# A change to a kernel

A Trainium2 kernel in Tile for eight cores. Each change is traced through the code before it is run; then its result is given, and at the end why.

## The inputs

From the reference program:

~~~python
kernel_name = 'mk_seq_postln_d2_jaxref_r4_c0d7a4'
~~~

The reference program's inputs, by name, type and shape, before any split over the cores:

~~~text
L0_attn_x: bfloat16 [4, 1024, 256]
L0_attn_Wq: bfloat16 [256, 256]
L0_attn_Wk: bfloat16 [256, 256]
L0_attn_Wv: bfloat16 [256, 256]
L0_attn_Wo: bfloat16 [256, 256]
L0_attn_Wg: bfloat16 [16, 256]
L0_attn_bg: bfloat16 [16]
L0_ffn_router_DE: bfloat16 [256, 8]
L0_ffn_w_in_shared_FD: bfloat16 [512, 256]
L0_ffn_w_out_shared_DF: bfloat16 [256, 512]
L0_ffn_w_swiglu_FD: bfloat16 [512, 256]
L0_ffn_w_in_eDF: bfloat16 [8, 256, 512]
L0_ffn_w_swiglu_eDF: bfloat16 [8, 256, 512]
L0_ffn_w_out_eFD: bfloat16 [8, 512, 256]
L1_attn_Wk: bfloat16 [256, 256]
L1_attn_bk: bfloat16 [256]
L1_attn_Wq: bfloat16 [256, 256]
L1_attn_bq: bfloat16 [256]
L1_attn_Wv: bfloat16 [256, 256]
L1_attn_bv: bfloat16 [256]
L1_attn_Wlr: bfloat16 [256, 1]
L1_attn_blr: bfloat16 [1]
L1_attn_W1: bfloat16 [256, 256]
L1_attn_b1: bfloat16 [256]
L1_attn_W2: bfloat16 [256, 256]
L1_attn_b2: bfloat16 [256]
L1_ffn_W1: bfloat16 [1024, 256]
L1_ffn_b1: bfloat16 [1024]
L1_ffn_W2: bfloat16 [256, 1024]
L1_ffn_b2: bfloat16 [256]
~~~

## The kernel

This version passes the check below. Parts that the changes do not touch are left out, as marked.

~~~python
import numpy as np
import ml_dtypes
import concourse.bass as bass
from concourse import mybir
BF = mybir.dt.bfloat16
F32 = mybir.dt.float32
AF = mybir.ActivationFunctionType
OP = mybir.AluOpType
AX = mybir.AxisListType
P = 128
def input_shard_spec():
    return {"L0_attn_x": (("core_a", "core_b"), None, None)}
def _consts():
    r = np.arange(P)
    ident = np.eye(P)
# ... lines 16 to 18 left out
    ones = np.ones((P, P))
# ... lines 20 to 23 left out
    same = (r[:, None] // 64 == r[None, :] // 64) * 1.0
# ... lines 25 to 28 left out
def kernel(tc, ins, outs):
    nc = tc.nc
    G = [list(range(8))]
    V, S, T, PL = nc.vector, nc.scalar, nc.tensor, nc.gpsimd
# ... lines 33 to 35 left out
    with ExitStack() as es:
        cp = es.enter_context(tc.sbuf_pool(name="cst", bufs=1))
        sb = es.enter_context(tc.sbuf_pool(name="sb", bufs=1))
        wk = es.enter_context(tc.sbuf_pool(name="wk", bufs=2))
# ... lines 40 to 43 left out
        s1p = ses.enter_context(tc.sbuf_pool(name="s1p", bufs=1))
        s1w = ses.enter_context(tc.sbuf_pool(name="s1w", bufs=2))
        pps = {t: es.enter_context(tc.tile_pool(name="ps" + t, bufs=n, space=bass.MemoryType.PSUM))
               for t, n in (("a", 3), ("b", 3), ("y", 2))}
        def psa(shape, dt=F32, tag="a"):
            return pps[tag].tile(shape, dt, tag=tag, name="ps_" + tag)
        def t_(name, shape, dt=BF, pool=None, tag=None):
            return (pool or sb).tile(shape, dt, name=name, tag=tag or name)
# ... lines 52 to 56 left out
        cc = ces.enter_context(tc.collective(replica_groups=G, shared_outs=[g2r[:], g1r[:], w2n[:], w1n[:]], sems=4))
# ... lines 58 to 64 left out
        def ldw(name, key, eng, pool=None):
            w = ins[key]
            n, d = w.shape
            tl = t_(name, [P, n // P, d], pool=pool)
            eng.dma_start(out=tl[:], in_=w[:, :].rearrange("(o p) d -> p o d", p=P))
            return tl
        def bcast_row(name, key, n, eng, dt=BF):
            tl = t_(name, [P, n], dt)
            src = ins[key]
            eng.dma_start(out=tl[:], in_=src[:].unsqueeze(0).broadcast_to([P, n]))
            return tl
        def col(name, key, n, eng):
            tl = t_(name, [P, n // P])
            eng.dma_start(out=tl[:], in_=ins[key][:].rearrange("(o p) -> p o", p=P))
            return tl
        xp = t_("xp", [P, 4, 256], pool=s1p)
        xo = t_("xo", [P, 4, 256], pool=s1p)
        nc.scalar.dma_start(out=cst[:], in_=cst_d[:, :])
        wg_n = t_("wg_n", [16, 256], pool=s1p)
        nc.gpsimd.dma_start(out=wg_n[:], in_=ins["L0_attn_Wg"][:, :])
        bg_b = bcast_row("bg_b", "L0_attn_bg", 16, nc.gpsimd)
        nc.sync.dma_start(out=xo[:], in_=x_in[0, bass.ds(half * 512, 512), :].rearrange("(t p) d -> p t d", p=P))
        wk_n = ldw("wk_n", "L0_attn_Wk", nc.scalar, s1p)
        wv_n = ldw("wv_n", "L0_attn_Wv", nc.scalar, s1p)
        wq_n = ldw("wq_n", "L0_attn_Wq", nc.sync, s1p)
        nc.scalar.preload_act_table_set("natural_log_exp_and_others")
        nc.sync.dma_start(out=xp[:], in_=x_in[0, 0:512, :].rearrange("(t p) d -> p t d", p=P))
        wo_n = ldw("wo_n", "L0_attn_Wo", nc.sync, s1p)
        rt = t_("rt", [P, 2, 8])
        nc.sync.dma_start(out=rt[:], in_=ins["L0_ffn_router_DE"][:, :].rearrange("(k p) e -> p k e", p=P))
        nc.sync.dma_start(out=flag[:], in_=flag_d[bass.ds(half, 1), :].rearrange("a p -> p a"))
        ident = cst[:, 0:P]
# ... lines 97 to 99 left out
        ones = cst[:, 4 * P:5 * P]
# ... lines 101 to 107 left out
        wsi_n = ldw("wsi_n", "L0_ffn_w_in_shared_FD", nc.sync, m2)
        wss_n = ldw("wss_n", "L0_ffn_w_swiglu_FD", nc.sync, m2)
        wso_n = ldw("wso_n", "L0_ffn_w_out_shared_DF", nc.sync, m2)
# ... lines 111 to 113 left out
        for e in range(8):
            nc.sync.dma_start(out=win[:, e], in_=ins["L0_ffn_w_in_eDF"][e].rearrange("(k p) f -> p k f", p=P))
            nc.sync.dma_start(out=wsw[:, e], in_=ins["L0_ffn_w_swiglu_eDF"][e].rearrange("(k p) f -> p k f", p=P))
            nc.sync.dma_start(out=wou[:, e], in_=ins["L0_ffn_w_out_eFD"][e].rearrange("(k p) d -> p k d", p=P))
        lwk = ldw("lwk", "L1_attn_Wk", nc.sync)
        lwv = t_("lwv", [P, 2, 257])
        nc.sync.dma_start(out=lwv[:, :, 0:256], in_=ins["L1_attn_Wv"][:, :].rearrange("(k p) d -> p k d", p=P))
        nc.sync.dma_start(out=lwv[:, :, 256:257], in_=ins["L1_attn_Wlr"][:, :].rearrange("(k p) d -> p k d", p=P))
        lw1 = ldw("lw1", "L1_attn_W1", nc.sync)
        lw2 = ldw("lw2", "L1_attn_W2", nc.sync)
        lwq = ldw("lwq", "L1_attn_Wq", nc.sync)
        bk_c = col("bk_c", "L1_attn_bk", 256, nc.gpsimd)
# ... lines 126 to 138 stand in the diff
        nc.sync.dma_start(out=lw1s[:], in_=ins["L1_attn_W1"][bass.ds(r0, 128), bass.ds(c0, 64)])
        nc.sync.dma_start(out=lw2s[:], in_=ins["L1_attn_W2"][bass.ds(r0, 128), bass.ds(c0, 64)])
        def transpose_w(dst, src, no, nk, evac, tag="a", scale=None):
            per = 8
            jobs = [(k, o) for k in range(nk) for o in range(no)]
            dflat = dst.rearrange("p k c -> p (k c)")
            for i in range(0, len(jobs), per):
                grp = jobs[i:i + per]
                ps = psa([P, 8 * P], BF, tag)
                for j, (k, o) in enumerate(grp):
                    T.transpose(ps[:, j * P:(j + 1) * P], src[:, o, k * P:(k + 1) * P], ident)
                n = len(grp) * P
                b = i * P
                evac(dflat[:, b:b + n], ps[:, 0:n])
        def ev_v(o, i):
            V.tensor_copy(o, i)
        def ev_s(o, i):
            S.copy(o, i)
        def phi2(dst, ps):
            n = ps.shape[-1]
            tmp = s1w.tile([P, n], BF, name="phA", tag="phA")
            rl = s1w.tile([P, n], BF, name="phB", tag="phB")
            S.activation(tmp[:], ps, AF.Exp)
            S.activation(rl[:], ps, AF.Relu)
            V.scalar_tensor_tensor(dst, tmp[:], 1.0, rl[:], OP.min, OP.add)
        def phi(dst, ps):
            n = ps.shape[-1]
            tmp = s1w.tile([P, n], BF, name="phA", tag="phA")
            S.activation(tmp[:], ps, AF.Exp)
            V.tensor_scalar(tmp[:], tmp[:], 1.0, None, OP.min)
            V.scalar_tensor_tensor(dst, ps, 1.0, tmp[:], OP.add, OP.max)
        mhalf = t_("mhalf", [P, 4], F32, pool=cp)
        PL.memset(mhalf[:], -0.5)
        def ln_stats(src, mv, rs):
            st = wk.tile([P, 6], F32, name="ln_st", tag="ln_st")
            V.bn_stats(st[:], src)
            V.bn_aggr(mv, st[:])
            V.tensor_scalar(rs, mv[:, 1:2], 1e-5, None, OP.add)
            PL.tensor_tensor(rs, rs, mhalf[:, 0:1], OP.pow)
        def layernorm(src, dst):
            mv = wk.tile([P, 2], F32, name="ln_mv", tag="ln_mv")
            rs = wk.tile([P, 1], F32, name="ln_rs", tag="ln_rs")
            ln_stats(src, mv[:], rs[:])
            V.tensor_scalar(dst, src, mv[:, 0:1], rs[:], OP.subtract, OP.mult)
        xr = t_("xr", [P, 2, 272], pool=s1p)
        V.memset(xr[:], 0.0)
        veo = [t_("veo%d" % c, [P, 2, 2, 288], pool=s1p) for c in range(4)]
        for c in range(4):
            V.memset(veo[c][:], 0.0)
        wkT = t_("wkT", [P, 2, 256], pool=s1p)
        wvT = t_("wvT", [P, 2, 256], pool=s1p)
# ... lines 190 to 195 left out
        ps = psa([P, 2, 16], BF)
# ... lines 197 to 224 left out
        ps = psa([P, 512], BF)
# ... lines 226 to 240 left out
        transpose_w(wvT[:], wv_n[:], 2, 2, ev_s)
        def par(ap):
            return ap.rearrange("p a c -> p (a c)")[:, 0:2 * 304 - 32].rearrange("p c -> p c")
        def vview(c, hl):
            f = veo[c][:, hl].rearrange("p a c -> p (a c)")
            o = []
            for b in range(2):
                s = f[:, b * 288:b * 288 + 256].rearrange("p (g x) -> p g x", x=32)
                o.append(s[:, :, b * 16:b * 16 + 16])
            return o
        for c in range(4):
# ... lines 252 to 254 left out
            pv = ps[:].rearrange("p (g x) -> p g x", x=32)
            hi, lo = vview(c, 0), vview(c, 1)
            for b in range(2):
                S.copy(hi[b], pv[:, :, b * 16:b * 16 + 16])
            for b in range(2):
                V.tensor_sub(lo[b], pv[:, :, b * 16:b * 16 + 16], hi[b])
        eqT = t_("eqT", [P, 2, 512], pool=s1p)
        qdT = t_("qdT", [P, 2, 512], pool=s1p)
        lgE = t_("lgE", [P, 64, 16], pool=s1p)
        S.copy(lgE[:], lgb[:, 4:8, :].rearrange("p a b -> p (a b)").unsqueeze(2).broadcast_to([P, 64, 16]))
# ... lines 265 to 271 left out
        for k in range(2):
            PL.tensor_copy(xr[:, k, k * P:(k + 1) * P], ident)
            PL.tensor_copy(xr[:, k, 256:264], rt[:, k, :])
        ps = psa([P, 4, 128], BF)
        for k in range(2):
            for o in range(2):
                T.transpose(ps[:, 2 * k + o, :], wo_n[:, o, k * P:(k + 1) * P], ident)
        S.copy(woT[:, :, 0:256], ps[:].rearrange("p (k o) c -> p k (o c)", k=2))
        ps = psa([P, 3, 8])
        for k in range(2):
            for o in range(2):
                T.matmul(ps[:, k, :], lhsT=wo_n[:, o, k * P:(k + 1) * P], rhs=rt[:, o, :], start=(o == 0), stop=(o == 1))
        for o in range(2):
            T.matmul(ps[:, 2, :], lhsT=ones, rhs=rt[:, o, :], start=(o == 0), stop=(o == 1))
        csr = t_("csr", [P, 8], F32)
        S.copy(csr[:], ps[:, 2, :])
        S.copy(woT[:, :, 256:264], ps[:, 0:2, :])
        V.tensor_sub(woT[:, :, 264:272], ps[:, 0:2, :], woT[:, :, 256:264])
        x1 = t_("x1", [P, 4, 256])
        x1T = t_("x1T", [P, 2, 512], pool=m2)
# ... lines 292 to 297 stand in the diff
        def gather(base, c, tp=None):
            oh = m2w.tile([P, 8, 64], BF, name="oh%d" % c, tag="oh%d" % c)
            ohg = m2w.tile([P, 8, 64], BF, name="ohg", tag="ohg")
            V.tensor_tensor(oh[:], iota[:, base:base + 64].unsqueeze(1).broadcast_to([P, 8, 64]),
                            r1[:, c, :].unsqueeze(2).broadcast_to([P, 8, 64]), OP.is_equal)
            V.tensor_mul(ohg[:], oh[:], gtb[:, c, :].unsqueeze(2).broadcast_to([P, 8, 64]))
            for a in range(2):
                ps = psa([P, 8, 64])
                T.matmul(ps[:], lhsT=x1[:, c, a * P:(a + 1) * P], rhs=ohg[:], start=True, stop=True)
                S.copy(xg[:, a, :, c, :], ps[:])
# ... lines 308 to 318 left out
        def ph_e(c):
            V.scalar_tensor_tensor(tm[:, c, :], csr[:], mv1[:, c, 0:1], scr[:, c, 8:16], OP.mult, OP.subtract)
            V.tensor_sub(sc[:, c, :], scr[:, c, 0:8], tm[:, c, :])
            V.max(m8[:, c, :], sc[:, c, :])
            V.tensor_scalar(msk[:, c, :], sc[:, c, :], m8[:, c, 1:2], None, OP.is_ge)
            ps = psa([P, 8])
            T.matmul(ps[:], lhsT=trs, rhs=msk[:, c, :], start=True, stop=True)
            V.tensor_scalar(nrs[:, c:c + 1], rs1[:, c:c + 1], -1.0, None, OP.mult)
            S.activation(gt[:, c, :], sc[:, c, :], AF.Exp, scale=nrs[:, c:c + 1])
            V.tensor_scalar(gt[:, c, :], gt[:, c, :], 1.0, None, OP.add)
            V.reciprocal(gt[:, c, :], gt[:, c, :])
            V.tensor_copy(gtb[:, c, :], gt[:, c, :])
            V.scalar_tensor_tensor(r1[:, c, :], ps[:], 1.0, msk[:, c, :], OP.add, OP.mult)
            gather(0, c)
        Dms, Phs, yhs = {}, {}, {}
        late = []
        def ph_a(c):
            B = Bs[c]
            Dm = s1w.tile([P, 16, 64], F32, name="Dm", tag="Dm")
            for j in range(2):
                ps = psa([P, 8, 64])
                T.matmul(ps[:], lhsT=aftb, rhs=B[:, 8 * j:8 * j + 8, :], start=True, stop=False)
                T.matmul(ps[:], lhsT=ident, rhs=n64.unsqueeze(1).broadcast_to([P, 8, 64]), start=False, stop=True)
                S.activation(Dm[:, 8 * j:8 * j + 8, :], ps[:], AF.Exp)
            Dms[c] = Dm
        def ph_b(c):
            Dm = Dms[c]
            Dv = Dm[:].rearrange("s (a r b) t -> s r a b t", a=2, r=4)
            tk = slice(c * P, (c + 1) * P)
# ... lines 348 to 358 left out
            for g in range(2):
                gs = slice(8 * g, 8 * g + 8)
# ... lines 361 to 380 left out
        def ph_d(c):
            yhl = yhs[c]
            tk = slice(c * P, (c + 1) * P)
            ps = psa([P, 272], tag="y")
            for k in range(2):
                T.matmul(ps[:], lhsT=xoT[:, k, tk], rhs=xr[:, k, :], start=(k == 0), stop=False)
# ... lines 387 to 390 left out
            late.append(V.tensor_copy(scr[:, c, :], ps[:, 256:272]))
            V.tensor_scalar(x1[:, c, :], ps[:, 0:256], mv1[:, c, 0:1], rs1[:, c:c + 1], OP.subtract, OP.mult)
            ps = psa([P, 2, 128], BF)
            for a in range(2):
                T.transpose(ps[:, a, :], x1[:, c, a * P:(a + 1) * P], ident)
            S.copy(x1T[:, :, tk], ps[:])
# ... lines 397 to 401 left out
        transpose_w(xpT[:], xp[:], 4, 2, ev_s)
        gates(xpT, 0)
        vall = t_("vall", [P, 4, 256], pool=s1p)
        for t in range(0, 4, 2):
# ... lines 406 to 409 left out
            S.copy(vall[:, t:t + 2, :], ps[:])
        ps = psa([P, 8, 16])
        for c in range(4):
            T.matmul(ps[:, c, :], lhsT=aft, rhs=lgb[:, c, :], start=True, stop=(c == 3))
            for d in range(c + 1, 4):
                T.matmul(ps[:, c, :], lhsT=ones, rhs=lgb[:, d, :], start=False, stop=(d == 3))
        T.matmul(ps[:, 4:8, :], lhsT=aftb, rhs=lgb[:, 4:8, :], start=True, stop=True)
        eS = t_("eS", [P, 8, 16], pool=s1p)
        S.activation(eS[:], ps[:], AF.Exp)
        kd = t_("kd", [P, 8, 16, 16], pool=s1p)
        for t in range(0, 8, 2):
            ps = psa([P, 2, 256])
            for u in range(2):
                xT = xpT if t < 4 else xoT
                c = ((t + u) % 4) * P
                for k in range(2):
                    T.matmul(ps[:, u, :], lhsT=xT[:, k, c:c + P], rhs=wkT[:, k, :], start=(k == 0), stop=(k == 1))
            ka = s1w.tile([P, 512], BF, name="ka", tag="ka")
            phi2(ka[:], ps[:].rearrange("p a b -> p (a b)"))
            eng = PL if t < 4 else V
            eng.tensor_tensor(kd[:, t:t + 2].rearrange("p a b c -> p (a b) c"),
# ... lines 431 to 443 stand in the diff
            c, j = i // 2, 64 * (i % 2)
            ps = psa([P, 2, 128])
            for h in range(2):
# ... lines 447 to 452 stand in the diff
        run("a2 b1")
        wsiT = t_("wsiT", [P, 2, 512], pool=m2)
        wssT = t_("wssT", [P, 2, 512], pool=m2)
        wsoT = t_("wsoT", [P, 4, 256], pool=m2)
# ... lines 457 to 462 stand in the diff
        V.tensor_reduce(cmax[:], ps[:], AX.X, OP.max)
        V.tensor_copy(cmxi[:], cmax[:])
        ses.close()
        m2b = mes.enter_context(tc.sbuf_pool(name="m2b", bufs=1, reuse_waits="tile"))
        m2c = mes.enter_context(tc.sbuf_pool(name="m2c", bufs=2, reuse_waits="tile"))
        oe = t_("oe", [P, 8, 2, 256], pool=m2b)
        ovf = t_("ovf", [P, 4, 256], pool=m2b)
        PL.memset(ovf[:], 0.0)
        def transp(c):
            q0 = 64 * (c % 2)
            ps = psa([P, 8, 128], BF)
# ... lines 474 to 480 stand in the diff
                xe = xg[:, :, e].rearrange("p k a b -> p k (a b)")
# ... lines 482 to 499 stand in the diff
            ps = psa([P, 2, 256], tag="y")
            for j in range(2):
                for f in range(4):
                    T.matmul(ps[:, j, :], lhsT=hT[:, f, j * P:(j + 1) * P], rhs=wo_[:, f, :], start=(f == 0), stop=(f == 3))
            S.copy(oe[:, e] if dst is None else dst, ps[:])
        def scatter(ps, c, first, last):
            q0 = 64 * (c % 2)
            for e in range(8):
                T.matmul(ps[:], lhsT=ohT[q0:q0 + 64, c // 2, e, :], rhs=oe[q0:q0 + 64, e, c // 2, :],
                         start=(first and e == 0), stop=(last and e == 7))
        hs = t_("hs", [P, 4, 512], pool=m2)
        for f in range(4):
            p1 = psa([P, 512])
            for k in range(2):
                T.matmul(p1[:], lhsT=wsiT[:, k, f * P:(f + 1) * P], rhs=x1T[:, k, :], start=(k == 0), stop=(k == 1))
            p2 = psa([P, 512], tag="b")
            for k in range(2):
                T.matmul(p2[:], lhsT=wssT[:, k, f * P:(f + 1) * P], rhs=x1T[:, k, :], start=(k == 0), stop=(k == 1))
# ... lines 518 to 523 stand in the diff
            if prev is not None:
                expert_out(e - 1, prev)
# ... lines 526 to 532 stand in the diff
            V.memset(ovs[:], 0.0)
            with tc.For_i(0, 8, 1) as e:
                ee = bass.ds(e, 1)
                xo_e = t_("xo_e", [P, 2, 4, 64], pool=m2b)
                oT_e = t_("oT_e", [P, 2, 128], pool=m2b)
                oo_e = t_("oo_e", [P, 2, 256], pool=m2b)
                wa = t_("wa", [P, 2, 512], pool=m2b)
                wb = t_("wb", [P, 2, 512], pool=m2b)
                wc = t_("wc", [P, 4, 256], pool=m2b)
                V.tensor_copy(wa[:], win[:, ee, :, :].rearrange("p a k f -> p (a k) f"))
                V.tensor_copy(wb[:], wsw[:, ee, :, :].rearrange("p a k f -> p (a k) f"))
                V.tensor_copy(wc[:], wou[:, ee, :, :].rearrange("p a k f -> p (a k) f"))
                for c in range(4):
                    q0 = 64 * (c % 2)
                    oh = m2c.tile([P, 64], BF, name="ohf", tag="ohf")
                    ohg = m2c.tile([P, 64], BF, name="ohfg", tag="ohfg")
                    V.tensor_tensor(oh[:], iota[:, 64:128], r1[:, c, ee].broadcast_to([P, 64]), OP.is_equal)
                    V.tensor_tensor(ohg[:], oh[:], gtb[:, c, ee].broadcast_to([P, 64]), OP.mult)
                    for a in range(2):
                        ps = psa([P, 64])
                        T.matmul(ps[:], lhsT=x1[:, c, a * P:(a + 1) * P], rhs=ohg[:], start=True, stop=True)
                        S.copy(xo_e[:, a, c, :], ps[:])
# ... lines 555 to 696 stand in the diff
            V.scalar_tensor_tensor(a[:], g[:], -1.0, g[:], OP.mult, OP.max)
            q = t_("gq" + name, [P, 66], F32)
# ... lines 699 to 708 stand in the diff
            V.scalar_tensor_tensor(bn[:], q[:, 64:66], -0.01, wp[:, 64:66], OP.mult, OP.add)
            inc = cc.remote_dma_broadcast_einops(wn[:], wm[:], remote_sem=sem, repeat="R p f -> S p R f")
            cc.wait_inc(sem, inc, acquire=[wn[:]])
            return bn
# ... lines 713 to 792 stand in the diff
~~~

## The check

Each version is built for the chip and then run in the instruction-level simulator with its race detector on. The run must end, and the outputs must be finite and agree with the reference within bounds. A version can fail by a data race, a semaphore race, a deadlock, NaN or inf, wrong values, a read of memory that it has not written, or a refusal by the build. The simulator fills memory that was never written with NaN and refuses most reads of bytes that still belong to an earlier tile. Tile gives a tile its slot at its first write; tiles of one tag take their slots in the order in which the code first writes them, while other ready work may be reordered; a deadlock over slots is found when the kernel is built.

## Change 1, to the kernel above

~~~diff
--- before.py
+++ after.py
@@ -126,13 +126,12 @@
         b1_c = col("b1_c", "L1_attn_b1", 256, nc.gpsimd)
         b2_c = col("b2_c", "L1_attn_b2", 256, nc.gpsimd)
         bq_c = col("bq_c", "L1_attn_bq", 256, nc.gpsimd)
-        bk_b = bcast_row("bk_b", "L1_attn_bk", 256, nc.gpsimd)
-        bv_b = bcast_row("bv_b", "L1_attn_bv", 256, nc.gpsimd)
-        b1_b = bcast_row("b1_b", "L1_attn_b1", 256, nc.gpsimd)
-        b2_b = bcast_row("b2_b", "L1_attn_b2", 256, nc.gpsimd)
+        bv_c = col("bv_c", "L1_attn_bv", 256, nc.gpsimd)
         blr_b = bcast_row("blr_b", "L1_attn_blr", 1, nc.gpsimd)
         fb1_c = col("fb1_c", "L1_ffn_b1", 1024, nc.gpsimd)
         fb2_b = bcast_row("fb2_b", "L1_ffn_b2", 256, nc.gpsimd)
+        f1_n = ldw("f1_n", "L1_ffn_W1", nc.sync)
+        f2_n = ldw("f2_n", "L1_ffn_W2", nc.sync)
         lw1s = t_("lw1s", [P, 64])
         lw2s = t_("lw2s", [P, 64])
         r0, c0 = (pid // 4) * 128, (pid % 4) * 64
@@ -292,6 +291,9 @@
         mv1 = t_("mv1", [P, 4, 2], F32)
         rs1 = t_("rs1", [P, 4], F32)
         scr = t_("scr", [P, 4, 16], F32)
+        lw2T = t_("lw2T", [P, 2, 256])
+        bkf, bvf, fb1f = t_("bkf", [P, 2], F32), t_("bvf", [P, 2], F32), t_("fb1f", [P, 8], F32)
+        wlrB = t_("wlrB", [P, 2, P])
         xg = t_("xg", [P, 2, 8, 4, 64], pool=m2)
         ohT = t_("ohT", [P, 2, 8, 128], pool=m2)
         ohs = {}
@@ -431,13 +433,14 @@
                               ka[:].rearrange("p (b c) -> p b c", c=16),
                               eS[:, t:t + 2, :].rearrange("p a b -> p (a b)").unsqueeze(2).broadcast_to([P, 32, 16]), OP.mult)
         kdf = kd[:].rearrange("p a b c -> p a (b c)")
-        st = [t_("st%d" % i, [P, 2, 128], F32, pool=s1p) for i in range(8)]
+        st = []
         stm = [t_("stm%d" % i, [P, 2, 128], pool=s1p) for i in range(8)]
         bd2 = bdm.unsqueeze(1).broadcast_to([P, 2, 128])
         ps = psa([P, 2, 128])
         for h in range(2):
             for c in range(4):
                 T.matmul(ps[:, h, :], lhsT=kdf[:, c, h * P:(h + 1) * P], rhs=vall[:, c, h * P:(h + 1) * P], start=(c == 0), stop=(c == 3))
+        st.append(s1w.tile([P, 2, 128], F32, name="st", tag="st"))
         S.mul(st[0][:], ps[:], flag[:])
         PL.tensor_tensor(stm[0][:], st[0][:], bd2, OP.mult)
         for i in range(7):
@@ -447,6 +450,7 @@
                 for b in range(2):
                     T.matmul(ps[:, h, :], lhsT=kdf[j:j + 64, 4 + c, h * P:(h + 1) * P], rhs=veo[c][j:j + 64, 0, b, h * P:(h + 1) * P],
                              start=(b == 0), stop=(b == 1))
+            st.append(s1w.tile([P, 2, 128], F32, name="st", tag="st"))
             for h in range(2):
                 V.scalar_tensor_tensor(st[i + 1][:, h, :], st[i][:, h, :], eqT[:, h, i * 64 + 63:i * 64 + 64], ps[:, h, :], OP.mult, OP.add)
             PL.tensor_tensor(stm[i + 1][:], st[i + 1][:], bd2, OP.mult)
@@ -457,6 +461,8 @@
         transpose_w(wsiT[:], wsi_n[:], 4, 2, ev_s)
         transpose_w(wssT[:], wss_n[:], 4, 2, ev_s)
         transpose_w(wsoT[:], wso_n[:], 2, 4, ev_s)
+        transpose_w(lw2T[:], lw2[:], 2, 2, ev_s)
+        PL.tensor_copy(wlrB[:], lwv[:, :, 256:257].broadcast_to([P, 2, P]))
         run("c0 a3 b2 d0 c1 e0 b3 d1 c2 e1 d2 c3 e2 d3 e3")
         ps = psa([P, 32])
         T.matmul(ps[:], lhsT=ones, rhs=msk[:].rearrange("p a b -> p (a b)"), start=True, stop=True)
@@ -474,7 +480,8 @@
             for e in range(8):
                 T.transpose(ps[q0:q0 + 64, e, :], ohs[c][:, e, :], ident)
             V.tensor_copy(ohT[q0:q0 + 64, c // 2], ps[q0:q0 + 64])
-        def expert(e, xe=None, wi=None, ws_=None):
+        last = {}
+        def expert(e, xe=None, wi=None, ws_=None, tag2="b"):
             wi = win[:, e] if wi is None else wi
             ws_ = wsw[:, e] if ws_ is None else ws_
             if xe is None:
@@ -482,18 +489,18 @@
             hT = m2c.tile([P, 4, 256], BF, name="hT", tag="hT")
             for fh in range(2):
                 p1 = psa([P, 2, 256])
-                p2 = psa([P, 2, 256], tag="b")
+                p2 = psa([P, 2, 256], tag=tag2)
                 for f in range(2):
                     ff = (2 * fh + f) * P
                     for k in range(2):
                         T.matmul(p1[:, f, :], lhsT=wi[:, k, ff:ff + P], rhs=xe[:, k],
                                  start=(k == 0), stop=(k == 1))
                     for k in range(2):
-                        T.matmul(p2[:, f, :], lhsT=ws_[:, k, ff:ff + P], rhs=xe[:, k],
+                        last["pe"] = T.matmul(p2[:, f, :], lhsT=ws_[:, k, ff:ff + P], rhs=xe[:, k],
                                  start=(k == 0), stop=(k == 1))
                 sl = m2c.tile([P, 2, 256], BF, name="sl2", tag="sl2")
                 S.activation(sl[:], p1[:], AF.Silu)
-                V.tensor_mul(hT[:, 2 * fh:2 * fh + 2, :], sl[:], p2[:])
+                last["dve"] = V.tensor_mul(hT[:, 2 * fh:2 * fh + 2, :], sl[:], p2[:])
             return hT
         def expert_out(e, hT, dst=None, wo_=None):
             wo_ = wou[:, e] if wo_ is None else wo_
@@ -518,6 +525,47 @@
             sl = wk.tile([P, 512], BF, name="sl", tag="sl")
             S.activation(sl[:], p1[:], AF.Silu)
             V.tensor_mul(hs[:, f, :], sl[:], p2[:])
+        with tc.issue_after(late[-1].ins):
+            V.tensor_copy(bkf[:], bk_c[:])
+            V.tensor_copy(bvf[:], bv_c[:])
+            V.tensor_copy(fb1f[:], fb1_c[:])
+        onf = t_("onf", [P, P], F32)
+        PL.memset(onf[:], 1.0)
+        tsum = t_("tsum", [P, 2, 2], F32)
+        thr = t_("thr", [P, 2, 2], F32)
+        flats = [w[:].rearrange("p a b -> p (a b)") for w in (f1_n, f2_n)]
+        def tern_sum(w, g):
+            V.tensor_reduce(tsum[:, w, g:g + 1], flats[w][:, 1024 * g:1024 * g + 1024], AX.X, OP.add, apply_absolute_value=True)
+        def tern_thr(w):
+            ps = psa([P, 2], tag="y")
+            T.matmul(ps[:], lhsT=onf[:], rhs=tsum[:, w, :], start=True, stop=True)
+            V.tensor_reduce(thr[:, w, 0:1], ps[:], AX.X, OP.add)
+            V.tensor_scalar(thr[:, w, 0:1], thr[:, w, 0:1], 0.5 / 262144.0, 0.5e-5, OP.mult, OP.add)
+            V.tensor_scalar(thr[:, w, 1:2], thr[:, w, 0:1], -1.0, None, OP.mult)
+        def tern_q(w, g):
+            fl = flats[w][:, 1024 * g:1024 * g + 1024]
+            ta = m2c.tile([P, 1024], BF, name="tern_a", tag="tern_a")
+            tb = m2c.tile([P, 1024], BF, name="tern_b", tag="tern_b")
+            V.tensor_scalar(ta[:], fl, thr[:, w, 0:1], -1.0, OP.is_gt, OP.add)
+            V.tensor_scalar(tb[:], fl, thr[:, w, 1:2], None, OP.is_ge)
+            V.tensor_add(fl, ta[:], tb[:])
+        def side(e):
+            if e == 0:
+                tern_sum(0, 0)
+                tern_sum(0, 1)
+            elif e == 1:
+                tern_thr(0)
+                tern_q(0, 0)
+            elif e == 2:
+                tern_q(0, 1)
+            elif e == 3:
+                tern_sum(1, 0)
+                tern_sum(1, 1)
+            elif e == 4:
+                tern_thr(1)
+                tern_q(1, 0)
+            elif e == 5:
+                tern_q(1, 1)
         prev = None
         for e in range(8):
             hT = expert(e)
@@ -526,7 +574,15 @@
             prev = hT
             if 2 <= e < 6:
                 transp(e - 2)
-        expert_out(7, prev)
+            with tc.issue_after(last["dve"].ins):
+                side(e)
+        with tc.issue_after(last["pe"].ins):
+            expert_out(7, prev)
+            pss = [psa([P, 256], tag=t) for t in ("b", "b", "b", "y")]
+            for c in range(4):
+                T.matmul(pss[c][:], lhsT=ident, rhs=x1[:, c, :], start=True, stop=False)
+                for f in range(4):
+                    T.matmul(pss[c][:], lhsT=hs[:, f, c * P:(c + 1) * P], rhs=wsoT[:, f, :], start=False, stop=False)
         ovr = nc.values_load(cmxi[0:1, 0:1], min_val=0, max_val=128)
         with tc.If(ovr > 64):
             ovs = t_("ovs", [P, 4, 256], F32, pool=m2b)
@@ -555,142 +611,140 @@
                     ps = psa([P, 128], BF)
                     T.transpose(ps[q0:q0 + 64, :], oh[:], ident)
                     V.tensor_copy(oT_e[q0:q0 + 64, c // 2], ps[q0:q0 + 64])
-                hT = expert(0, xo_e[:].rearrange("p k a b -> p k (a b)"), wa, wb)
+                hT = expert(0, xo_e[:].rearrange("p k a b -> p k (a b)"), wa, wb, "a")
                 expert_out(0, hT, oo_e[:], wc)
                 for c in range(4):
                     q0 = 64 * (c % 2)
-                    ps = psa([P, 256], tag="b")
+                    ps = psa([P, 256])
                     T.matmul(ps[:], lhsT=oT_e[q0:q0 + 64, c // 2, :], rhs=oo_e[q0:q0 + 64, c // 2, :], start=True, stop=True)
                     V.tensor_add(ovs[:, c, :], ovs[:, c, :], ps[:])
             V.tensor_copy(ovf[:], ovs[:])
+        def ln_pair(srcs, dsts):
+            st = wk.tile([P, 2, 6], F32, name="lp_st", tag="lp_st")
+            mv = wk.tile([P, 2, 2], F32, name="lp_mv", tag="lp_mv")
+            rs = wk.tile([P, 2], F32, name="lp_rs", tag="lp_rs")
+            for u in range(2):
+                V.bn_stats(st[:, u, :], srcs[u])
+                V.bn_aggr(mv[:, u, :], st[:, u, :])
+            V.tensor_scalar(rs[:].unsqueeze(2), mv[:, :, 1:2], 1e-5, None, OP.add)
+            PL.tensor_tensor(rs[:], rs[:], mhalf[:, 0:2], OP.pow)
+            for u in range(2):
+                V.tensor_scalar(dsts[u], srcs[u], mv[:, u, 0:1], rs[:, u:u + 1], OP.subtract, OP.mult)
+        def flip_pair(dst, src, g):
+            ps = psa([P, 2, 256], BF)
+            for a in range(2):
+                for u in range(2):
+                    T.transpose(ps[:, a, u * P:(u + 1) * P], src[:, 2 * g + u, a * P:(a + 1) * P], ident)
+            S.copy(dst[:, :, 256 * g:256 * g + 256], ps[:])
         x2 = t_("x2", [P, 4, 256])
         x2T = t_("x2T", [P, 2, 512])
         for c in range(4):
-            ps = psa([P, 256], tag="b")
-            T.matmul(ps[:], lhsT=ident, rhs=x1[:, c, :], start=True, stop=False)
-            T.matmul(ps[:], lhsT=ident, rhs=ovf[:, c, :], start=False, stop=False)
-            for f in range(4):
-                T.matmul(ps[:], lhsT=hs[:, f, c * P:(c + 1) * P], rhs=wsoT[:, f, :], start=False, stop=False)
-            scatter(ps, c, False, True)
-            layernorm(ps[:], x2[:, c, :])
-            ps = psa([P, 2, 128], BF)
-            for a in range(2):
-                T.transpose(ps[:, a, :], x2[:, c, a * P:(a + 1) * P], ident)
-            S.copy(x2T[:, :, c * P:(c + 1) * P], ps[:])
+            T.matmul(pss[c][:], lhsT=ident, rhs=ovf[:, c, :], start=False, stop=False)
+        for g in range(2):
+            for e in range(8):
+                for c in (2 * g, 2 * g + 1):
+                    q0 = 64 * (c % 2)
+                    T.matmul(pss[c][:], lhsT=ohT[q0:q0 + 64, c // 2, e, :], rhs=oe[q0:q0 + 64, e, c // 2, :], start=False, stop=(e == 7))
+        for g in range(2):
+            ln_pair([pss[2 * g][:], pss[2 * g + 1][:]], [x2[:, 2 * g, :], x2[:, 2 * g + 1, :]])
+            flip_pair(x2T, x2, g)
         mes.close()
         lt = es.enter_context(tc.sbuf_pool(name="lt", bufs=1, reuse_waits="tile"))
-        f1_n = ldw("f1_n", "L1_ffn_W1", nc.sync, lt)
-        f2_n = ldw("f2_n", "L1_ffn_W2", nc.sync, lt)
-        lw2T = t_("lw2T", [P, 2, 256], pool=lt)
-        transpose_w(lw2T[:], lw2[:], 2, 2, ev_s)
-        h0T = t_("h0T", [P, 2, 512], pool=lt)
-        qmT = t_("qmT", [P, 2, 512], pool=lt)
-        h1T = t_("h1T", [P, 2, 512], pool=lt)
-        for h in range(2):
-            ps = psa([P, 512])
-            for k in range(2):
-                T.matmul(ps[:], lhsT=lwk[:, k, h * P:(h + 1) * P], rhs=x2T[:, k, :], start=(k == 0), stop=(k == 1))
-            S.activation(h0T[:, h, :], ps[:], AF.Identity, bias=bk_c[:, h:h + 1])
-        for h in range(2):
-            ps = psa([P, 512])
-            for k in range(2):
-                T.matmul(ps[:], lhsT=lw1[:, k, h * P:(h + 1) * P], rhs=h0T[:, k, :], start=(k == 0), stop=(k == 1))
-            sl = wk.tile([P, 512], BF, name="sl", tag="sl")
-            S.activation(sl[:], ps[:], AF.Silu, bias=b1_c[:, h:h + 1])
-            V.tensor_add(h1T[:, h, :], h0T[:, h, :], sl[:])
-        h0 = t_("h0", [P, 4, 256], pool=lt)
-        vm = t_("vm", [P, 4, 256], F32, pool=lt)
-        z1 = t_("z1", [P, 4, 256], F32, pool=lt)
-        z2 = t_("z2", [P, 4, 256], F32, pool=lt)
-        h1 = t_("h1", [P, 4, 256], pool=lt)
-        aw = t_("aw", [P, 4], F32)
+        def tl(name, dt=BF, shape=(P, 2, 512)):
+            return t_(name, list(shape), dt, pool=lt)
+        h0T, h1T, qmT, hvT, s2T, weT = tl("h0T"), tl("h1T"), tl("qmT"), tl("hvT"), tl("s2T"), tl("weT")
+        d2T, d1T, dz2T, dz1T, dhT = tl("d2T"), tl("d1T"), tl("dz2T"), tl("dz1T"), tl("dhT")
+        awb = tl("awb", BF, (P, 512))
         hbl = t_("hbl", [P, 1], F32)
         with tc.issue_after(late[-1].ins):
             V.tensor_scalar(hbl[:], blr_b[:], 0.5, None, OP.mult)
-        def b2(t):
-            return t[:].unsqueeze(1).broadcast_to([P, 2, 256])
-        for c in range(0, 4, 2):
-            ps = psa([P, 2, 256])
-            for u in range(2):
-                for k in range(2):
-                    T.matmul(ps[:, u, :], lhsT=h1T[:, k, (c + u) * P:(c + u + 1) * P], rhs=lw2[:, k, :], start=(k == 0), stop=(k == 1))
-            V.tensor_tensor(z2[:, c:c + 2, :], ps[:], b2(b2_b), OP.add)
-        for c in range(0, 4, 2):
-            ps = psa([P, 2, 256])
-            for u in range(2):
-                for k in range(2):
-                    T.matmul(ps[:, u, :], lhsT=x2T[:, k, (c + u) * P:(c + u + 1) * P], rhs=lwk[:, k, :], start=(k == 0), stop=(k == 1))
-            V.tensor_tensor(h0[:, c:c + 2, :], ps[:], b2(bk_b), OP.add)
-        for c in range(4):
-            ps = psa([P, 257])
+        def proj(ps, w, src, h):
             for k in range(2):
-                T.matmul(ps[:], lhsT=x2T[:, k, c * P:(c + 1) * P], rhs=lwv[:, k, :], start=(k == 0), stop=(k == 1))
-            V.tensor_tensor(vm[:, c, :], ps[:, 0:256], bv_b[:], OP.add)
-            S.activation(aw[:, c:c + 1], ps[:, 256:257], AF.Tanh, scale=0.5, bias=hbl[:])
-        V.tensor_scalar(aw[:], aw[:], 1.0, 0.5 * 0.1 * 2.0 / 256.0, OP.add, OP.mult)
-        for c in range(0, 4, 2):
-            ps = psa([P, 2, 256])
-            for u in range(2):
-                for k in range(2):
-                    T.matmul(ps[:, u, :], lhsT=h0T[:, k, (c + u) * P:(c + u + 1) * P], rhs=lw1[:, k, :], start=(k == 0), stop=(k == 1))
-            V.tensor_tensor(z1[:, c:c + 2, :], ps[:], b2(b1_b), OP.add)
-        ps = psa([P, 4, 256], BF)
-        for c in range(4):
-            for a in range(2):
-                T.transpose(ps[:, c, a * P:(a + 1) * P], h1T[:, a, c * P:(c + 1) * P], ident)
-        V.tensor_copy(h1[:], ps[:])
-        hv = t_("hv", [P, 4, 256], pool=lt)
-        V.tensor_sub(hv[:], h1[:], vm[:])
-        s2 = t_("s2", [P, 4, 256], pool=lt)
-        d2 = t_("d2", [P, 4, 256], pool=lt)
-        d1 = t_("d1", [P, 4, 256], pool=lt)
-        S.activation(s2[:], z2[:], AF.Silu)
-        S.activation(d2[:], z2[:], AF.Derivative_silu)
-        S.activation(d1[:], z1[:], AF.Derivative_silu)
-        V.tensor_add(hv[:], hv[:], s2[:])
-        we = t_("we", [P, 4, 256], pool=lt)
-        dz2 = t_("dz2", [P, 4, 256], pool=lt)
-        dz1 = t_("dz1", [P, 4, 256], pool=lt)
-        for c in range(4):
-            V.tensor_scalar(we[:, c, :], hv[:, c, :], aw[:, c:c + 1], None, OP.mult)
-        V.tensor_mul(dz2[:], we[:], d2[:])
+                T.matmul(ps, lhsT=w[:, k, h * P:(h + 1) * P], rhs=src[:, k, :], start=(k == 0), stop=(k == 1))
+        pz1 = [psa([P, 512], tag="y") for h in range(2)]
+        for h in range(2):
+            ps = psa([P, 512])
+            proj(ps[:], lwk, x2T, h)
+            if h == 0:
+                S.activation(h0T[:, h, :], ps[:], AF.Identity, bias=bk_c[:, h:h + 1])
+            else:
+                V.tensor_scalar(h0T[:, h, :], ps[:], bkf[:, h:h + 1], None, OP.add)
+        for h in range(2):
+            proj(pz1[h][:], lw1, h0T, h)
+            sl = wk.tile([P, 512], BF, name="sl", tag="sl")
+            S.activation(sl[:], pz1[h][:], AF.Silu, bias=b1_c[:, h:h + 1])
+            V.tensor_add(h1T[:, h, :], h0T[:, h, :], sl[:])
+        pv = [psa([P, 512]) for h in range(2)]
+        for h in range(2):
+            proj(pv[h][:], lwv, x2T, h)
+        pl = psa([P, 512])
+        for k in range(2):
+            T.matmul(pl[:], lhsT=wlrB[:, k, :], rhs=x2T[:, k, :], start=(k == 0), stop=(k == 1))
+        pz2 = [psa([P, 512], tag="b") for h in range(2)]
+        for h in range(2):
+            proj(pz2[h][:], lw2, h1T, h)
+            V.scalar_tensor_tensor(hvT[:, h, :], pv[h][:], bvf[:, h:h + 1], h1T[:, h, :], OP.add, OP.subtract)
+            S.activation(s2T[:, h, :], pz2[h][:], AF.Silu, bias=b2_c[:, h:h + 1])
+        S.activation(awb[:], pl[:], AF.Tanh, scale=0.5, bias=hbl[:])
+        V.tensor_scalar(awb[:], awb[:], 1.0, 0.5 * 0.1 * 2.0 / 256.0, OP.add, OP.mult)
+        for h in range(2):
+            S.activation(d2T[:, h, :], pz2[h][:], AF.Derivative_silu, bias=b2_c[:, h:h + 1])
+        for h in range(2):
+            S.activation(d1T[:, h, :], pz1[h][:], AF.Derivative_silu, bias=b1_c[:, h:h + 1])
+        nc.scalar.preload_act_table_set("silu_and_others")
+        for h in range(2):
+            V.tensor_sub(s2T[:, h, :], s2T[:, h, :], hvT[:, h, :])
+            V.tensor_mul(weT[:, h, :], s2T[:, h, :], awb[:])
+            V.tensor_mul(dz2T[:, h, :], weT[:, h, :], d2T[:, h, :])
+        def nat(src, dst, evs):
+            for g in range(2):
+                ps = psa([P, 2, 256], BF)
+                for u in range(2):
+                    for a in range(2):
+                        T.transpose(ps[:, u, a * P:(a + 1) * P], src[:, a, (2 * g + u) * P:(2 * g + u + 1) * P], ident)
+                evs[g](dst[:, 2 * g:2 * g + 2, :], ps[:])
+        h0, h1, dz2, dz1 = [t_(n, [P, 4, 256], pool=lt) for n in ("h0", "h1", "dz2", "dz1")]
+        nat(h1T, h1, (ev_s, ev_s))
+        nat(h0T, h0, (ev_s, ev_s))
+        for h in range(2):
+            ps = psa([P, 512], tag="b")
+            proj(ps[:], lw2T, dz2T, h)
+            V.tensor_add(dhT[:, h, :], ps[:], weT[:, h, :])
+            V.tensor_mul(dz1T[:, h, :], dhT[:, h, :], d1T[:, h, :])
+        nat(dz2T, dz2, (ev_s, ev_s))
         def grads(hh, dz, gs, recv_t, sem):
-            ps = psa([P, 2, 256])
+            ps = psa([P, 2, 256], tag="b")
             for a in range(2):
                 for c in range(4):
                     T.matmul(ps[:, a, :], lhsT=hh[:, c, a * P:(a + 1) * P], rhs=dz[:, c, :], start=(c == 0), stop=(c == 3))
-            pb = psa([P, 2])
+            pb = psa([P, 2], tag="b")
             for a in range(2):
                 for c in range(4):
-                    T.matmul(pb[:, a:a + 1], lhsT=dz[:, c, a * P:(a + 1) * P], rhs=ones[:, 0:1], start=(c == 0), stop=(c == 3))
+                    last["g"] = T.matmul(pb[:, a:a + 1], lhsT=dz[:, c, a * P:(a + 1) * P], rhs=ones[:, 0:1], start=(c == 0), stop=(c == 3))
+            S.copy(gs[:, 0:4, 0:64], ps[:, 0, :].rearrange("p (b f) -> p b f", f=64))
+            V.tensor_copy(gs[:, 4:8, 0:64], ps[:, 1, :].rearrange("p (b f) -> p b f", f=64))
             V.tensor_copy(gs[:, :, 64:66], pb[:].unsqueeze(1).broadcast_to([P, 8, 2]))
-            S.copy(gs[:, :, 0:64], ps[:].rearrange("p a (b f) -> p (a b) f", f=64))
             inc = cc.remote_dma_broadcast_einops(recv_t[:], gs[:], remote_sem=sem, rearrange="R p S f -> S p R f")
             cc.wait_inc(sem, inc, acquire=[recv_t[:]])
         g2s = t_("g2s", [P, 8, 66], pool=lt)
         g1s = t_("g1s", [P, 8, 66], pool=lt)
-        dz2T = t_("dz2T", [P, 2, 512], pool=lt)
-        ps = psa([P, 2, 512], BF)
-        for a in range(2):
-            for c in range(4):
-                T.transpose(ps[:, a, c * P:(c + 1) * P], dz2[:, c, a * P:(a + 1) * P], ident)
-        V.tensor_copy(dz2T[:], ps[:])
-        for c in range(0, 4, 2):
-            ps = psa([P, 2, 256])
-            for u in range(2):
-                for k in range(2):
-                    T.matmul(ps[:, u, :], lhsT=dz2T[:, k, (c + u) * P:(c + u + 1) * P], rhs=lw2T[:, k, :], start=(k == 0), stop=(k == 1))
-            dh = wk.tile([P, 2, 256], BF, name="dh", tag="dh")
-            V.tensor_add(dh[:], ps[:], we[:, c:c + 2, :])
-            V.tensor_mul(dz1[:, c:c + 2, :], dh[:], d1[:, c:c + 2, :])
         grads(h1, dz2, g2s, g2r, cc.sems[0])
+        nat(dz1T, dz1, (ev_s, ev_v))
         grads(h0, dz1, g1s, g1r, cc.sems[1])
-        for h in range(2):
-            ps = psa([P, 512])
-            for k in range(2):
-                T.matmul(ps[:], lhsT=lwq[:, k, h * P:(h + 1) * P], rhs=x2T[:, k, :], start=(k == 0), stop=(k == 1))
-            S.activation(qmT[:, h, :], ps[:], AF.Identity, bias=bq_c[:, h:h + 1])
+        f1T = t_("f1T", [P, 2, 1024], pool=lt)
+        f2T = t_("f2T", [P, 8, 256], pool=lt)
+        with tc.issue_after(last["g"].ins):
+            for h in range(2):
+                ps = psa([P, 512])
+                proj(ps[:], lwq, x2T, h)
+                S.activation(qmT[:, h, :], ps[:], AF.Identity, bias=bq_c[:, h:h + 1])
+            transpose_w(f1T[:], f1_n[:], 8, 2, ev_s)
+            transpose_w(f2T[:], f2_n[:], 2, 8, ev_s)
         def update(name, gr, ws, bc, wn, sem):
+            wp = t_("wp" + name, [P, 66], F32)
+            with tc.issue_after(late[-1].ins):
+                V.tensor_scalar(wp[:, 0:64], ws[:], 1.0 - 1e-4, None, OP.mult)
+                V.tensor_scalar(wp[:, 64:66], bc[:], 1.0 - 1e-4, None, OP.mult)
             g = t_("g" + name, [P, 66], F32)
             V.tensor_reduce(g[:], gr[:].rearrange("p r f -> p f r"), AX.X, OP.add)
             a = t_("ga" + name, [P, 66], F32)
@@ -699,10 +753,6 @@
             V.tensor_scalar(a[:], a[:], 1e-8, None, OP.add)
             V.reciprocal(a[:], a[:])
             V.tensor_mul(q[:], g[:], a[:])
-            wp = t_("wp" + name, [P, 66], F32)
-            with tc.issue_after(late[-1].ins):
-                V.tensor_scalar(wp[:, 0:64], ws[:], 1.0 - 1e-4, None, OP.mult)
-                V.tensor_scalar(wp[:, 64:66], bc[:], 1.0 - 1e-4, None, OP.mult)
             wm = t_("wm" + name, [P, 64])
             V.scalar_tensor_tensor(wm[:], q[:, 0:64], -0.01, wp[:, 0:64], OP.mult, OP.add)
             bn = t_("bn" + name, [P, 2], F32)
@@ -713,80 +763,74 @@
         b2n = update("2", g2r, lw2s, b2_c, w2n, cc.sems[2])
         b1n = update("1", g1r, lw1s, b1_c, w1n, cc.sems[3])
         ces.close()
-        fin = [t_("fin%d" % t, [P, 8, 256], pool=lt) for t in range(4)]
-        cc = es.enter_context(tc.collective(replica_groups=G, shared_outs=[f[:] for f in fin], sems=4))
-        f1T = t_("f1T", [P, 2, 1024], pool=lt)
-        f2T = t_("f2T", [P, 8, 256], pool=lt)
-        def ternary(name, wn_):
-            flat = wn_[:].rearrange("p a b -> p (a b)")
-            s = t_("ts" + name, [P, 1], F32)
-            V.tensor_reduce(s[:], flat, AX.X, OP.add, apply_absolute_value=True)
-            onf = t_("onf", [P, P], F32, pool=lt)
-            V.memset(onf[:], 1.0)
-            ps = psa([P, 1])
-            T.matmul(ps[:], lhsT=onf[:], rhs=s[:], start=True, stop=True)
-            th = t_("th" + name, [P, 1], F32)
-            nth = t_("nth" + name, [P, 1], F32)
-            V.tensor_scalar(th[:], ps[:], 0.5 / 262144.0, 0.5e-5, OP.mult, OP.add)
-            V.tensor_scalar(nth[:], th[:], -1.0, None, OP.mult)
-            a = t_("tern_a", [P, 2048], pool=lt)
-            b = t_("tern_b", [P, 2048], pool=lt)
-            V.tensor_scalar(a[:], flat, th[:], -1.0, OP.is_gt, OP.add)
-            V.tensor_scalar(b[:], flat, nth[:], None, OP.is_ge)
-            V.tensor_add(flat, a[:], b[:])
-        ternary("1", f1_n)
-        ternary("2", f2_n)
-        transpose_w(f1T[:], f1_n[:], 8, 2, ev_s)
-        transpose_w(f2T[:], f2_n[:], 2, 8, ev_s)
+        fin = [t_("fin%d" % t, [P, 8, 512], pool=lt) for t in range(2)]
+        cc = es.enter_context(tc.collective(replica_groups=G, shared_outs=[f[:] for f in fin], sems=2))
         w1v = w1n[:].rearrange("p (a b) f -> p a (b f)", a=2)
         w2v = w2n[:].rearrange("p (a b) f -> p a (b f)", a=2)
+        bhl = t_("bhl", [P, 2, 2])
+        V.tensor_copy(bhl[:, :, 0], b2n[:])
+        V.tensor_sub(bhl[:, :, 1], b2n[:], bhl[:, :, 0])
+        ps = psa([2, 256], tag="y")
+        for h in range(2):
+            T.matmul(ps[:, h * P:(h + 1) * P], lhsT=bhl[:, h, :], rhs=ident, start=True, stop=True)
+        brow = t_("brow", [2, 256])
+        S.copy(brow[:], ps[:])
         hT = t_("rhT", [P, 2, 512], pool=lt)
-        rT = t_("rrT", [P, 2, 512], pool=lt)
         for h in range(2):
             ps = psa([P, 512])
-            for k in range(2):
-                T.matmul(ps[:], lhsT=w1v[:, k, h * P:(h + 1) * P], rhs=qmT[:, k, :], start=(k == 0), stop=(k == 1))
+            proj(ps[:], w1v, qmT, h)
             sl = wk.tile([P, 512], BF, name="sl", tag="sl")
             S.activation(sl[:], ps[:], AF.Silu, bias=b1n[:, h:h + 1])
             V.tensor_add(hT[:, h, :], qmT[:, h, :], sl[:])
-        for h in range(2):
-            ps = psa([P, 512])
-            for k in range(2):
-                T.matmul(ps[:], lhsT=w2v[:, k, h * P:(h + 1) * P], rhs=hT[:, k, :], start=(k == 0), stop=(k == 1))
-            sl = wk.tile([P, 512], BF, name="sl", tag="sl")
-            S.activation(sl[:], ps[:], AF.Silu, bias=b2n[:, h:h + 1])
-            V.tensor_add(rT[:, h, :], hT[:, h, :], sl[:])
         x3 = t_("x3", [P, 4, 256], pool=lt)
         x3T = t_("x3T", [P, 2, 512], pool=lt)
-        for c in range(4):
-            ps = psa([P, 256], BF)
-            for a in range(2):
-                T.transpose(ps[:, a * P:(a + 1) * P], rT[:, a, c * P:(c + 1) * P], ident)
-            xs = wk.tile([P, 256], F32, name="xs", tag="xs")
-            V.tensor_add(xs[:], ps[:], x2[:, c, :])
-            layernorm(xs[:], x3[:, c, :])
-            ps = psa([P, 2, 128], BF)
-            for a in range(2):
-                T.transpose(ps[:, a, :], x3[:, c, a * P:(a + 1) * P], ident)
-            S.copy(x3T[:, :, c * P:(c + 1) * P], ps[:])
+        xs = t_("xs4", [P, 4, 256], F32, pool=lt)
+        rsl = t_("rsl", [P, 4, 256], pool=lt)
+        def retr(g):
+            pz = psa([P, 2, 256])
+            ph = psa([P, 2, 256], tag="b")
+            for u in range(2):
+                c = 2 * g + u
+                tk = slice(c * P, (c + 1) * P)
+                for k in range(2):
+                    T.matmul(pz[:, u, :], lhsT=hT[:, k, tk], rhs=w2v[:, k, :], start=(k == 0), stop=False)
+                T.matmul(pz[:, u, :], lhsT=ones[0:2, :], rhs=brow[:], start=False, stop=True)
+            for u in range(2):
+                c = 2 * g + u
+                tk = slice(c * P, (c + 1) * P)
+                T.matmul(ph[:, u, :], lhsT=ident, rhs=x2[:, c, :], start=True, stop=False)
+                for a in range(2):
+                    T.matmul(ph[:, u, a * P:(a + 1) * P], lhsT=hT[:, a, tk], rhs=ident, start=False, stop=(a == 1))
+            S.activation(rsl[:, 2 * g:2 * g + 2, :], pz[:], AF.Silu)
+            V.tensor_add(xs[:, 2 * g:2 * g + 2, :], ph[:], rsl[:, 2 * g:2 * g + 2, :])
+            ln_pair([xs[:, 2 * g, :], xs[:, 2 * g + 1, :]], [x3[:, 2 * g, :], x3[:, 2 * g + 1, :]])
+            flip_pair(x3T, x3, g)
+        retr(0)
+        retr(1)
         fh = t_("fh", [P, 8, 512], pool=lt)
-        for f in range(8):
-            ps = psa([P, 512])
-            for k in range(2):
-                T.matmul(ps[:], lhsT=f1T[:, k, f * P:(f + 1) * P], rhs=x3T[:, k, :], start=(k == 0), stop=(k == 1))
-            S.activation(fh[:, f, :], ps[:], AF.Relu, bias=fb1_c[:, f:f + 1])
-        ov = out[:, :, :].rearrange("b s d -> (b s) d").rearrange("(r t p) d -> t p r d", r=8, t=4)
-        xb = t_("xb", [P, 4, 256], F32, pool=lt)
-        V.tensor_tensor(xb[:], x3[:], fb2_b[:].unsqueeze(1).broadcast_to([P, 4, 256]), OP.add)
-        for c in range(4):
-            ps = psa([P, 256])
-            for f in range(8):
-                T.matmul(ps[:], lhsT=fh[:, f, c * P:(c + 1) * P], rhs=f2T[:, f, :], start=(f == 0), stop=(f == 7))
-            xs = wk.tile([P, 256], F32, name="xs", tag="xs")
-            V.tensor_add(xs[:], ps[:], xb[:, c, :])
-            o = wk.tile([P, 256], BF, name="fo", tag="fo")
-            layernorm(xs[:], o[:])
-            sem = cc.sems[c]
-            inc = cc.remote_dma_broadcast_einops(fin[c][:], o[:], remote_sem=sem, repeat="R p f -> S p R f")
-            cc.wait_inc(sem, inc, acquire=[fin[c][:]])
-            nc.sync.dma_start(out=ov[c], in_=fin[c][:])
+        ov = out[:, :, :].rearrange("b s d -> (b s) d").rearrange("(r g u p) d -> g p r u d", r=8, g=2, u=2)
+        for g in range(2):
+            tk = slice(256 * g, 256 * g + 256)
+            for f in range(0, 8, 2):
+                ps = psa([P, 2, 256])
+                for j in range(2):
+                    for k in range(2):
+                        T.matmul(ps[:, j, :], lhsT=f1T[:, k, (f + j) * P:(f + j + 1) * P], rhs=x3T[:, k, tk], start=(k == 0), stop=(k == 1))
+                S.activation(fh[:, f, tk], ps[:, 0, :], AF.Relu, bias=fb1_c[:, f:f + 1])
+                V.tensor_scalar(fh[:, f + 1, tk], ps[:, 1, :], fb1f[:, f + 1:f + 2], 0.0, OP.add, OP.max)
+            po = []
+            for u in range(2):
+                c = 2 * g + u
+                ps = psa([P, 256], tag="b")
+                T.matmul(ps[:], lhsT=ident, rhs=x3[:, c, :], start=True, stop=False)
+                T.matmul(ps[:], lhsT=ones[0:1, :], rhs=fb2_b[0:1, :], start=False, stop=False)
+                for f in range(8):
+                    T.matmul(ps[:], lhsT=fh[:, f, c * P:(c + 1) * P], rhs=f2T[:, f, :], start=False, stop=(f == 7))
+                po.append(ps)
+            o = wk.tile([P, 2, 256], BF, name="fo", tag="fo")
+            ln_pair([po[0][:], po[1][:]], [o[:, 0, :], o[:, 1, :]])
+            sem = cc.sems[g]
+            inc = cc.remote_dma_broadcast_einops(fin[g][:], o[:].rearrange("p u d -> p (u d)"), remote_sem=sem, repeat="R p f -> S p R f")
+            cc.wait_inc(sem, inc, acquire=[fin[g][:]])
+            for u, eng in ((0, nc.sync), (1, nc.scalar)):
+                eng.dma_start(out=ov[g][:, :, u, :], in_=fin[g][:, :, u * 256:(u + 1) * 256])
~~~

### Trace

1. Hunks in order.
 - Loads: four broadcast bias rows go, `bv_c` comes; `f1_n`, `f2_n` (4 KiB per partition each) move to `sb`.
 - New `bkf`, `bvf`, `fb1f`, `wlrB`; `lw2T` moves to `sb`.
 - `st` becomes a rotating tag of `s1w` (2 slots).
 - `lw2T` and `wlrB` are filled before the `run("c0 ...")` line.
 - `expert` takes `tag2` and records `last`.
 - Ternary work is cut into `side(e)`, with `tern_a`/`tern_b` in `m2c`.
 - `pss` opens three "b" banks and one "y" bank before the `If`; the overflow path moves from "b" to "a".
 - `ln_pair`, `flip_pair`; the scatter loop is interleaved.
 - Layer 1 becomes feature-major; `nat` is new; `grads`, `update` are reordered.
 - `retr` and `brow` replace the second retrieval stage; the final stage sends two pairs, `fin` [P, 8, 512], `sems=2`.

2. `st` rotation. st[0] takes slot 0 and st[1] slot 1; at i=1, st[2] needs slot 0. Readers of st[0] are `PL.tensor_tensor(stm[0][:], st[0][:]...)` and the i=0 `V.scalar_tensor_tensor`, both coded before st[2]'s first write. At i=6, st[7] takes slot 1 after st[5]'s last reader at i=5. Neither reader waits for the newer tile, so two slots suffice.

3. Does `pss` starve the PSUM tags? The pools are a=3, b=3, y=2, eight banks. After `expert(7)`, each "b" tile `p2` is freed by its `V.tensor_mul`, so three "b" first writes can go. `expert_out(7)` takes one "y" and frees it through `S.copy`; pss[3] keeps the other. Inside the loop `expert(..., "a")` has p1 and p2 on "a": fh=0 takes two, fh=1 p1 the third, fh=1 p2 reuses the first after its `S.activation`. `expert_out` has one "y" left and the `ovs` tiles are "a". No "b" is asked for before `ln_pair` reads `pss`. The cycle does not exist.

4. Accumulation in `pss`. Each c has a bank of its own. The `x1` matmul has `start=True`; hs, ovf and the eight scatter matmuls have `start=False`. By the Trainium skill's PSUM page, `first_mm` clears only its own bank's bits, so the interleaved c = 2g and 2g+1 do not touch each other. Row tiles at 0 and 64 go to different banks. `ovf` is zeroed by `PL.memset` and rewritten only in the `If`.

5. Ternary. `flats` are [P, 2048]; g=0 and g=1 cover 0..1023 and 1024..2047. Sums of w=0 run at e=0, the threshold at e=1, quantising at e=1 and 2. Is any half altered before it is summed? Both sums precede `tern_thr(0)`, whose result `tern_q` reads. For w=1 the order is e=3, 4, 5. `thr` is sum·0.5/262144 + 0.5e-5, the old constant. Values give (0+1), (-1+1), (-1+0), as before. `onf` is written by the PL memset before the matmul reads it. The `issue_after` edge points from DVE work to an earlier DVE multiply, so no cycle.

6. New biases. `bkf`, `bvf`, `fb1f` are F32 per-partition scalars written before the layer-1 reads. `wlrB` repeats column 256 of `lwv` over 128 columns, so `pl` carries the same logit on every partition; `awb` = (tanh + 1) times the old constant.

7. Signs. `hvT` = (pv + bv) − h1; then `s2T - hvT` = silu(z2) + h1 − v, the old `hv`. `dz2T` and `dz1T` follow. In `proj(ps[:], lw2T, dz2T, h)`, lw2T[:, k, o·P..] is the transpose of lw2[:, o, k·P..], so the output is W2·dz2 per token, as wanted.

8. Banks in layer 1. `pz1` holds both "y" slots, the second after pss[3] is read. The two h0T tiles free "a", then pv[0], pv[1], pl take three. `pz2` takes two "b", and the dh projection uses the third. `hvT` needs h1T, which comes from pz1, not from an "a" tile still waiting. `nat` gets "a" after hvT and tanh have read. The "y" for `brow` follows the d1T activations. No wait loops back.

9. Two engines on one bank: in `grads`, `S.copy` reads ps[:, 0] and `V.tensor_copy` reads ps[:, 1]; in the FFN, ACT reads ps[:, 0] and V reads ps[:, 1]. A collision counts even for two reads. Both pairs are on one PSUM tile, and Tile orders any same-bank pair of two engines within a tensor, so this costs time only.

10. `retr`. `pz` u=0: start, k=1, then the K=2 bias with stop; only then does u=1's start clear the bank's bits. Could u=1's start be moved ahead of u=0's bias matmul, which waits for `brow`? Same-bank TensorE instructions of one tile keep queue order under Tile, and matmuls write in issue order, so u=0 is complete. `ph` u: the x2 matmul covers 256 columns and sets their bits, then each half adds its transpose of `hT`. The first half carries no stop, and the skill states that `last_mm` has no observable effect. K=2 and K=128 matmuls both include row group 0, so they are not disjoint row tiles running side by side.

11. `brow`: `bhl[:, h, :]` [128, 2] against `ident` gives [2, 128] in separate columns of one bank; the second start clears bits but no data. Hi plus lo, summed by `ones[0:2, :]`, restores the bias. All four operands are BF on partition 0.

12. Final stage. f = 0, 2, 4, 6 fills `fh` for 256 tokens; each `po` adds x3, the bias row by K=1, and eight products. "b" needs two per g plus the freed `ph`. Output token index (r, g, u, p) equals the old (r, t, p) with t = 2g+u. `fin[g]` [P, 8, 512] takes [P, 512] from each core with sems[g], used once. Both DMAs read after the `acquire` wait.

13. `update` only moves `wp` earlier, and its inputs are loads. Space: `sb` grows by roughly 8 KiB of weights plus small tiles, `s1p` shrinks by 8 KiB with 2 KiB returned in `s1w`; the later 8 KiB of `tern` tiles come after `ses.close()`. The full total cannot be formed from the printed lines.

14. Whether the builder accepts the table name `"silu_and_others"` is not settled by any printed line; the Trainium skill lists sets of that form without this one. No printed line yields a fault. The riskiest access is u=1's `start=True` in the `pz` bank beside u=0's late bias matmul, closed by same-bank queue order. The forecast is a pass.

Verdict before the run: it passes the check (chance of passing: 78 in 100).

### Result

The version passed the check.

## Why change 1 passed

A near version deadlocked:

~~~text
concourse.bass_interp.DeadlockException: Deadlock detected!
Tile ps_a_1952 (needed by I-1924, BassTileConditionalBlock from kernel.py::587) is waiting for a slot of tag 'a' of pool 'psa' (bufs=3); only 1 of that tag's slots is held (by ps_a_1888), but this control-flow block can't start until as many are free as its body uses.
If the tiles on a line above must be live at the same time, raise bufs= for their tag or give some of them another tag.
Core 0, ins I-2052, InstMatmult from kernel.py::642 deadlocked waiting for instruction I-2049, InstTensorCopy from kernel.py::621 to complete in instruction I-2052
[cut]
~~~

From that version to this one:

~~~diff
--- before.py
+++ after.py
@@ -482,5 +482,5 @@
             V.tensor_copy(ohT[q0:q0 + 64, c // 2], ps[q0:q0 + 64])
         last = {}
-        def expert(e, xe=None, wi=None, ws_=None):
+        def expert(e, xe=None, wi=None, ws_=None, tag2="b"):
             wi = win[:, e] if wi is None else wi
             ws_ = wsw[:, e] if ws_ is None else ws_
@@ -490,5 +490,5 @@
             for fh in range(2):
                 p1 = psa([P, 2, 256])
-                p2 = psa([P, 2, 256], tag="b")
+                p2 = psa([P, 2, 256], tag=tag2)
                 for f in range(2):
                     ff = (2 * fh + f) * P
@@ -579,5 +579,5 @@
         with tc.issue_after(last["pe"].ins):
             expert_out(7, prev)
-            pss = [psa([P, 256], tag=t) for t in ("b", "b", "a", "y")]
+            pss = [psa([P, 256], tag=t) for t in ("b", "b", "b", "y")]
             for c in range(4):
                 T.matmul(pss[c][:], lhsT=ident, rhs=x1[:, c, :], start=True, stop=False)
@@ -612,9 +612,9 @@
                     T.transpose(ps[q0:q0 + 64, :], oh[:], ident)
                     V.tensor_copy(oT_e[q0:q0 + 64, c // 2], ps[q0:q0 + 64])
-                hT = expert(0, xo_e[:].rearrange("p k a b -> p k (a b)"), wa, wb)
+                hT = expert(0, xo_e[:].rearrange("p k a b -> p k (a b)"), wa, wb, "a")
                 expert_out(0, hT, oo_e[:], wc)
                 for c in range(4):
                     q0 = 64 * (c % 2)
-                    ps = psa([P, 256], tag="b")
+                    ps = psa([P, 256])
                     T.matmul(ps[:], lhsT=oT_e[q0:q0 + 64, c // 2, :], rhs=oo_e[q0:q0 + 64, c // 2, :], start=True, stop=True)
                     V.tensor_add(ovs[:, c, :], ovs[:, c, :], ps[:])
@@ -833,3 +833,4 @@
             inc = cc.remote_dma_broadcast_einops(fin[g][:], o[:].rearrange("p u d -> p (u d)"), remote_sem=sem, repeat="R p f -> S p R f")
             cc.wait_inc(sem, inc, acquire=[fin[g][:]])
-            nc.sync.dma_start(out=ov[g], in_=fin[g][:].rearrange("p r (u d) -> p r u d", u=2))
+            for u, eng in ((0, nc.sync), (1, nc.scalar)):
+                eng.dma_start(out=ov[g][:, :, u, :], in_=fin[g][:, :, u * 256:(u + 1) * 256])
~~~

The weak place is the four accumulators in `pss`, opened before `tc.If(ovr > 64)` and read only by `ln_pair` after it. Each holds its slot through the block. The message states the deciding rule: the control-flow block "can't start until as many are free as its body uses".

In this version `pss = [psa([P, 256], tag=t) for t in ("b", "b", "b", "y")]` holds all three "b" slots and one of two "y". The body then uses no "b": `expert(..., wa, wb, "a")` puts p2 on "a", and the overflow scatter is `ps = psa([P, 256])`. The body's "a" tiles find three slots with no holder across the block, and its only "y" is the tile of `expert_out(0, hT, oo_e[:], wc)`.

The near version used `("b", "b", "a", "y")`. The message names one "a" slot held, by ps_a_1888, while the block needs ps_a_1952; two of three slots were free and that was not enough, so the body uses three. In the printed code `pss[2]` is the only "a" tile opened before the block and read only after it, so it is the holder. `pss[2]` is freed only by work after the block, so the block waits forever. Two "b" were also held there while the body still used "b"; that tag would likely have blocked too, but this was not run alone. The kernel before the change opened these accumulators after the `If`, one c at a time, so no accumulator spanned it.

The trace in hindsight. The forecast was right. Step 3 decided it: all three "b" and one "y" held, body confined to "a" and one "y". It walked the slots in turn and did not state that the whole block waits until its slots are free, but its counts satisfy that rule. Step 13 left the space total open because lines are left out, and step 14 left the name `"silu_and_others"` open; the pass shows that the build had room and accepted the name. Steps 4, 9 and 10 are settled for the simulator only by the pass; for the chip they rest on the stated PSUM rules.

To carry over. When PSUM accumulators are opened before a Tile `If`, not touched by its body and finished after it, count per tag the slots held across the block and check that the rest cover all the slots its body uses, since by the message the block can't start until as many are free as its body uses.
